# A change to a kernel

A Trainium2 kernel in Tile for eight cores. Each change is traced through the code before it is run; then its result is given, and at the end why.

## The inputs

From the reference program:

~~~python
kernel_name = 'mk_early_fusion_d1_tok_img768_r4_edd465'
~~~

The reference program's inputs, by name, type and shape, before any split over the cores:

~~~text
x: bfloat16 [32, 112, 112, 3]
txt: bfloat16 [32, 32, 192]
L0_tok_gamma: bfloat16 [3840]
L0_tok_beta: bfloat16 [3840]
L0_tok_W: bfloat16 [3840, 192]
L0_tok_b: bfloat16 [192]
L0_attn_w_qkv: bfloat16 [576, 192]
L0_attn_w_proj: bfloat16 [192, 192]
L0_attn_b_proj: bfloat16 [192]
L0_ffn_ln1_g: bfloat16 [192]
L0_ffn_ln1_b: bfloat16 [192]
L0_ffn_qkv_w: bfloat16 [576, 192]
L0_ffn_proj_w: bfloat16 [192, 192]
L0_ffn_proj_b: bfloat16 [192]
L0_ffn_ln2_g: bfloat16 [192]
L0_ffn_ln2_b: bfloat16 [192]
L0_ffn_gate_w: bfloat16 [8, 192]
L0_ffn_gate_b: bfloat16 [8]
L0_ffn_w1: bfloat16 [8, 768, 192]
L0_ffn_b1: bfloat16 [8, 768]
L0_ffn_w2: bfloat16 [8, 192, 768]
L0_ffn_b2: bfloat16 [8, 192]
~~~

## The kernel

This version passes the check below.

~~~python
import concourse.bass as bass
import concourse.tile as tile
from concourse import mybir
F32 = mybir.dt.float32
BF = mybir.dt.bfloat16
HF = mybir.dt.float16
ALU = mybir.AluOpType
ACT = mybir.ActivationFunctionType
AX = mybir.AxisListType
PSUM = bass.MemoryType.PSUM
GROUPS = [list(range(8))]
NT = 108
def input_shard_spec():
    s8 = ("core_a", "core_b", "hbm")
    return {
        "x": (s8, None, None, None),
        "txt": (s8, None, None),
        "L0_ffn_w1": (s8, None, None),
        "L0_ffn_w2": (s8, None, None),
    }
def dram_ap(t, offset, dims):
    base = t[tuple(slice(None) for _ in t.shape)]
    return bass.AP(tensor=base.tensor, offset=base.offset + offset, ap=[list(d) for d in dims])
def kernel(tc, ins, outs):
    nc = tc.nc
    out = outs[0]
    with tc.tile_pool(name="sb", bufs=1) as sb, \
         tc.tile_pool(name="wk", bufs=2) as wk:
        cur = {}
        def psum(**sizes):
            for k_ in reversed(list(cur)):
                cur.pop(k_)[0].__exit__(None, None, None)
            for k_, (n_, b_) in sizes.items():
                g_ = tc.tile_pool(name=f"ps_{k_}", bufs=b_, space=PSUM, reuse_waits="tile")
                cur[k_] = (g_, g_.__enter__(), n_)
        def pt_(k_, dt):
            _, pool, n_ = cur[k_]
            w_ = 512 if dt == F32 else 1024
            return pool.tile([128, w_] if n_ == 1 else [128, n_, w_], dt, name=f"t_{k_}", tag=k_)
        def big(dt=F32):
            return pt_("big", dt)
        def one(dt=F32):
            return pt_("one", dt)
        psum(tp=(1, 3), wp=(1, 3), one=(1, 2))
        xc = sb.tile([28, 7, 16, 48], BF, name="xc")
        xlr = sb.tile([28, 7, 2, 16, 3], BF, name="xlr")
        E = sb.tile([128, 384], BF, name="E")
        gam, bet = ins["L0_tok_gamma"], ins["L0_tok_beta"]
        gb = sb.tile([128, 2, 2, 15], BF, name="gb")
        wt = sb.tile([128, 2, 2880], BF, name="wt")
        wr = sb.tile([112, 2, 192], BF, name="wr")
        gr = sb.tile([112, 2], BF, name="gr")
        tokT = sb.tile([128, 8, 256], BF, name="tokT")
        tv = tokT[:].rearrange("p t (b c) -> p t b c", b=4)
        ones = sb.tile([128, 128], BF, name="ones")
        epst = sb.tile([128, 2], F32, name="epst")
        x = ins["x"]
        W = ins["L0_tok_W"]
        RW = 2880
        SORD = (3, 4, 0, 1, 2)
        EV = mybir.EngineType
        man = tc.manual_schedule()
        man.__enter__()
        def load_x(eng, w):
            eng.dma_start(out=xc[:, w, :, :], in_=dram_ap(x, 48 * w, [[16 * 336, 28], [336, 16], [1, 48]]))
        def load_w(eng, s):
            eng.dma_start(out=wt[:, :, s * 576:s * 576 + 576], in_=dram_ap(W, s * 576, [[RW, 128], [128 * RW, 2], [1, 576]]))
        nc.vector.memset(E[:], 0.0)
        nc.sync.dma_start(out=gb[:, :, 0, :], in_=dram_ap(gam, 0, [[15, 128], [1920, 2], [1, 15]]))
        nc.gpsimd.affine_select(out=E[:, 128:256], in_=E[:, 128:256], compare_op=ALU.not_equal, fill=1.0,
                                base=0, pattern=[[-1, 128]], channel_multiplier=1)
        for w, eng in enumerate((nc.sync, nc.scalar, nc.sync, nc.scalar, nc.sync, nc.scalar, nc.sync)):
            load_x(eng, w)
        nc.gpsimd.memset(wr[:, 1, :], 0.0)
        nc.gpsimd.memset(gr[:], 0.0)
        nc.gpsimd.memset(tv[:, :, :, 49:64], 0.0)
        nc.gpsimd.memset(tokT[:, 7, :], 0.0)
        for s in SORD:
            load_w(nc.gpsimd, s)
        nc.sync.dma_start(out=gb[:, :, 1, :], in_=dram_ap(bet, 0, [[15, 128], [1920, 2], [1, 15]]))
        ring = [(0, 0, 3, 240), (0, 48, 231, 240), (1, 0, 9, 15), (1, 64, 3612, 15)]
        for n, (a, p0, off, st) in enumerate(ring):
            nc.gpsimd.dma_start(out=gr[p0:p0 + 48, a:a + 1], in_=dram_ap(gam, off, [[st, 16], [1, 3], [1, 1]]))
            nc.sync.dma_start(out=wr[p0:p0 + 48, a, :], in_=dram_ap(W, off * 192, [[st * 192, 16], [192, 3], [1, 192]]))
        h = sb.tile([81, 4, 192], F32, name="h")
        nc.gpsimd.dma_start(out=h[49:81, :, :], in_=ins["txt"][:, :, :].rearrange("b t d -> t b d"))
        bt = sb.tile([1, 192], BF, name="bt")
        def row(v):
            return v[:].rearrange("(o d) -> o d", o=1)
        nc.gpsimd.dma_start(out=bt[:], in_=row(ins["L0_tok_b"]))
        wnat = [sb.tile([96, 8, 192], BF, name=f"wnat{a}") for a in range(2)]
        wvp = [sb.tile([97, 2, 384], HF, name=f"wvp{a}") for a in range(2)]
        wqk = [sb.tile([97, 2, 24, 32], HF, name=f"wqk{a}") for a in range(2)]
        pb = sb.tile([97, 2, 192], BF, name="pb")
        def load_wnat(a):
            qn, pn = (("L0_attn_w_qkv", "L0_attn_w_proj"), ("L0_ffn_qkv_w", "L0_ffn_proj_w"))[a]
            nc.sync.dma_start(out=wnat[a][:, 0:6, :], in_=ins[qn][:, :].rearrange("(i p) c -> p i c", p=96))
            nc.sync.dma_start(out=wnat[a][:, 6:8, :], in_=ins[pn][:, :].rearrange("(i p) c -> p i c", p=96))
        load_wnat(0)
        w1n = sb.tile([128, 6, 192], BF, name="w1n")
        nc.sync.dma_start(out=w1n[:], in_=ins["L0_ffn_w1"][0, :, :].rearrange("(i p) c -> p i c", p=128))
        w2n = sb.tile([96, 2, 768], BF, name="w2n")
        nc.sync.dma_start(out=w2n[:], in_=ins["L0_ffn_w2"][0, :, :].rearrange("(i p) c -> p i c", p=96))
        load_wnat(1)
        for a, n in enumerate(("L0_attn_b_proj", "L0_ffn_proj_b")):
            nc.gpsimd.dma_start(out=pb[96:97, a, :], in_=row(ins[n]))
        vec = sb.tile([12, 192], BF, name="vec")
        for i, n in enumerate(("L0_ffn_ln1_g", "L0_ffn_ln1_b", "L0_ffn_ln2_g", "L0_ffn_ln2_b")):
            nc.sync.dma_start(out=vec[i:i + 1, :], in_=row(ins[n]))
        nc.sync.dma_start(out=vec[4:12, :], in_=ins["L0_ffn_gate_w"][:, :])
        b1n = sb.tile([48, 128], BF, name="b1n")
        nc.sync.dma_start(out=b1n[:], in_=ins["L0_ffn_b1"][:, :].rearrange("e (i p) -> (e i) p", p=128))
        gtb = sb.tile([1, 8], BF, name="gtb")
        nc.sync.dma_start(out=gtb[:], in_=row(ins["L0_ffn_gate_b"]))
        b2s = sb.tile([8, 192], BF, name="b2s")
        nc.sync.dma_start(out=b2s[:], in_=ins["L0_ffn_b2"][:, :])
        ident = E[:, 128:256]
        def sh(d):
            return E[:, 128 + d:256 + d]
        nc.vector.memset(ones[:], 1.0)
        nc.vector.memset(epst[:, 0:1], 1e-3)
        nc.vector.memset(epst[:, 1:2], 1e-5)
        nc.vector.memset(xlr[:, 0, 0, :, :], 0.0)
        nc.vector.memset(xlr[:, 6, 1, :, :], 0.0)
        nc.scalar.preload_act_table_set("natural_log_exp_and_others")
        shr = sb.tile([128, 2, 128], BF, name="shr")
        nc.vector.tensor_copy(shr[:, 0, :], sh(1))
        nc.vector.memset(shr[:, 0, 15:128:16], 0.0)
        nc.vector.tensor_copy(shr[:, 1, :], sh(-1))
        nc.vector.memset(shr[:, 1, 0:128:16], 0.0)
        ih = sb.tile([128, 128], HF, name="ih")
        nc.vector.tensor_copy(ih[:], ident)
        q32 = sb.tile([128, 2], F32, name="q32")
        q32b = sb.tile([128, 2], BF, name="q32b")
        for u in range(2):
            nc.vector.tensor_reduce(out=q32[:, u:u + 1], in_=ident[:, u:128:32], axis=AX.X, op=ALU.add)
        nc.vector.tensor_copy(q32b[:], q32[:])
        gbf = sb.tile([128, 2, 15], F32, name="gbf")
        nc.vector.tensor_copy(gbf[:], gb[:, :, 0, :])
        warm = pt_("wp", F32)
        def dummy(k):
            for _ in range(k):
                nc.tensor.matmul(warm[:, 0:384], lhsT=E[:, 0:128], rhs=E[:], start=True, stop=True)
        dummy(2)
        ml_ps = one()
        for j in range(2):
            mm = [ident, shr[:, 0, :], shr[:, 1, :], sh(16), sh(-16), (sh(-112), sh(112))[j]]
            for n, m in enumerate(mm):
                nc.tensor.matmul(ml_ps[:, j:j + 1], lhsT=m, rhs=ones[:, 0:1], start=(n == 0), stop=(n == len(mm) - 1))
        dummy(8)
        mlr = sb.tile([128, 3], BF, name="mlr")
        nc.gpsimd.memset(mlr[:, 2:3], 1.0)
        D = sb.tile([128, 30, 128], HF, name="D")
        Dw = sb.tile([128, 6, 256], HF, name="Dw")
        wide = {}
        tps = [pt_("tp", BF) for _ in range(3)]
        tp2 = tps[2]
        KP = [128] * 6 + [96, 112]
        xcf = xc[:].rearrange("p w r f -> p w (r f)")
        xlf = xlr[:].rearrange("p w a r f -> p w (a r f)")
        tk = tv[:, :, :, 0:49].rearrange("p t b (k w) -> p t b k w", k=7)
        sqT = sb.tile([128, 8, 256], BF, name="sqT")
        def tsrc(P0, P1, t):
            return tps[t // 3][P0:P1, (t % 3) * 196:(t % 3) * 196 + 196].rearrange("p (w b k) -> p b k w", w=7, b=4)
        def tpo(P, t, w):
            return tps[t // 3][0:P, (t % 3) * 196 + w * 28:(t % 3) * 196 + w * 28 + 28]
        def build(n, s, j, c):
            g = gbf[:, j, s * 3 + c:s * 3 + c + 1]
            if (s, j) == (3, 1):
                o, src = Dw[:, c, :], E[:, 16:272]
                wide[(s, j, c)] = (Dw[:, c, 128:256], Dw[:, c, 0:128])
            elif (s, j) == (4, 0):
                o, src = Dw[:, 3 + c, :], E[:, 112:368]
                wide[(s, j, c)] = (Dw[:, 3 + c, 0:128], Dw[:, 3 + c, 128:256])
            else:
                o = D[:, n, :]
                src = (ident, shr[:, 0, :], shr[:, 1, :], sh(16), sh(-16))[s]
                wide[(s, j, c)] = (o, None)
            if n % 3 == 2:
                nc.scalar.activation(out=o, in_=src, func=ACT.Copy, scale=g)
            else:
                nc.vector.tensor_scalar(o, src, g, None, op0=ALU.mult)
        border = [(s, j, c) for s in SORD for j in range(2) for c in range(3)]
        for n in range(0, 21):
            build(n, *border[n])
        nc.vector.tensor_copy(mlr[:, 0:2], ml_ps[:, 0:2])
        nc.vector.tensor_copy(xlr[:, 1:7, 0, :, :], xc[:, 0:6, :, 45:48])
        nc.vector.tensor_copy(xlr[:, 0:6, 1, :, :], xc[:, 1:7, :, 0:3])
        for w in range(7):
            for t in range(6):
                o0 = (t // 3) * 384 + t % 3
                nc.tensor.transpose(tpo(128, t, w), xcf[:, w, o0:o0 + 382:3], ident[0:28, 0:28])
            dummy(2)
        for w in range(7):
            nc.tensor.transpose(tpo(96, 6, w), xlf[:, w, :], ident[0:28, 0:28])
        for w in range(7):
            nc.tensor.transpose(tpo(48, 7, w), xc[:, w, 15, :], ident[0:28, 0:28])
            nc.tensor.transpose(tp2[64:112, 196 + w * 28:224 + w * 28], xc[:, w, 0, :], ident[0:28, 0:28])
        for t in (0, 1, 2):
            nc.vector.tensor_copy(tk[:, t], tsrc(0, 128, t))
        for t in (3, 4, 5):
            nc.scalar.copy(tk[:, t], tsrc(0, 128, t))
        nc.vector.tensor_copy(tk[0:96, 6], tsrc(0, 96, 6))
        nc.vector.tensor_copy(tk[0:48, 7, :, 1:7, :], tsrc(0, 48, 7)[:, :, 0:6, :])
        nc.vector.tensor_copy(tk[64:112, 7, :, 0:6, :], tsrc(64, 112, 7)[:, :, 1:7, :])
        for n in range(21, 30):
            build(n, *border[n])
        nc.scalar.activation(out=sqT[:, 0:3, :], in_=tokT[:, 0:3, :], func=ACT.Square)
        nc.vector.tensor_tensor(out=sqT[:, 3:6, :], in0=tokT[:, 3:6, :], in1=tokT[:, 3:6, :], op=ALU.mult)
        nc.vector.tensor_tensor(out=sqT[0:96, 6, :], in0=tokT[0:96, 6, :], in1=tokT[0:96, 6, :], op=ALU.mult)
        nc.vector.tensor_tensor(out=sqT[0:112, 7, :], in0=tokT[0:112, 7, :], in1=tokT[0:112, 7, :], op=ALU.mult)
        weff = sb.tile([128, 8, 192], HF, name="weff")
        wp = [pt_("wp", F32) for _ in range(3)]
        def wchunk(s, j, c):
            return wt[:, j, s * 576 + c * 192:s * 576 + c * 192 + 192]
        def wpo(j, c):
            t = 3 * j + c
            return wp[t // 2][:, (t % 2) * 192:(t % 2) * 192 + 192]
        grf = sb.tile([112, 2], F32, name="grf")
        nc.gpsimd.tensor_copy(grf[:], gr[:])
        nc.gpsimd.tensor_scalar(weff[0:96, 6, :], wr[0:96, 0, :], grf[0:96, 0:1], None, op0=ALU.mult)
        nc.gpsimd.tensor_scalar(weff[0:112, 7, :], wr[:, 1, :], grf[:, 1:2], None, op0=ALU.mult)
        bw_ps = one()
        cnt = [0]
        def fold(s):
            for j in range(2):
                for c in range(3):
                    m, mx = wide[(s, j, c)]
                    t = 3 * j + c
                    nc.tensor.matmul(wpo(j, c), lhsT=m, rhs=wchunk(s, j, c), start=(s == SORD[0] and t % 2 == 0), stop=(s == SORD[4] and t % 2 == 1))
                    if mx is not None:
                        pend.append((j, c, s, mx))
            if s == SORD[1]:
                for j, c, s_, mx in pend:
                    nc.tensor.matmul(wpo(1 - j, c), lhsT=mx, rhs=wchunk(s_, j, c), start=False, stop=False)
        def bgsum(s):
            if s == SORD[0]:
                nc.tensor.matmul(bw_ps[:, 0:192], lhsT=E[:, 0:128], rhs=wchunk(s, 0, 0), start=True, stop=False)
            for j in range(2):
                for c in range(3):
                    g = cnt[0] % 4
                    cnt[0] += 1
                    nc.tensor.matmul(bw_ps[32 * g:32 * g + 2, 0:192], lhsT=gb[:, j, :, s * 3 + c], rhs=wchunk(s, j, c), start=False, stop=(cnt[0] > 26 and g > 0))
        pend = []
        fold(SORD[0])
        fold(SORD[1])
        bgsum(SORD[0])
        bgsum(SORD[1])
        st_ps = one()
        stv = st_ps[:, 0:4].rearrange("p (i u) -> p i u", i=2)
        fold(SORD[2])
        for i in range(2):
            for u, src in enumerate((tokT, sqT)):
                for t in range(8):
                    nc.tensor.matmul(stv[:, i, u:u + 1], lhsT=src[0:KP[t], t, 128 * i:128 * i + 128], rhs=mlr[0:KP[t], t // 3:t // 3 + 1],
                                     start=(t == 0), stop=(t == 7))
        fold(SORD[3])
        bgsum(SORD[2])
        bgsum(SORD[3])
        fold(SORD[4])
        def rstd(o, v, eps):
            nc.scalar.activation(out=o, in_=v, func=ACT.Ln, bias=eps, scale=1.0)
            return nc.scalar.activation(out=o, in_=o, func=ACT.Exp, scale=-0.5)
        m2 = sb.tile([128, 2, 2], F32, name="m2")
        nc.vector.tensor_scalar(m2[:], stv, 1.0 / 3840, None, op0=ALU.mult)
        pst = sb.tile([128, 4, 2], F32, name="pst")
        nc.vector.tensor_tensor(out=pst[:, 0, :], in0=m2[:, :, 0], in1=m2[:, :, 0], op=ALU.mult)
        nc.vector.tensor_tensor(out=pst[:, 1, :], in0=m2[:, :, 1], in1=pst[:, 0, :], op=ALU.subtract)
        rstd(pst[:, 2, :], pst[:, 1, :], epst[:, 0:1])
        nc.vector.scalar_tensor_tensor(out=pst[:, 3, :], in0=m2[:, :, 0], scalar=-1.0, in1=pst[:, 2, :], op0=ALU.mult, op1=ALU.mult)
        for b in range(3):
            (nc.vector.tensor_copy, nc.scalar.copy, nc.vector.tensor_copy)[b](
                weff[:, 2 * b:2 * b + 2, :], wp[b][:, 0:384].rearrange("p (t d) -> p t d", t=2))
        bgsum(SORD[4])
        nc.tensor.matmul(bw_ps[0:2, 0:192], lhsT=E[0:1, 127:129], rhs=bt[:], start=False, stop=True)
        bw = sb.tile([128, 192], HF, name="bw")
        nc.scalar.copy(bw[:], bw_ps[:, 0:192])
        mps = []
        cw_ps = None
        cbs = sb.tile([128, 192], F32, name="cbs")
        q1 = sb.tile([128, 2, 192], F32, name="q1")
        for i in range(2):
            mp = pt_("tp", F32)
            for t in (6, 7, 0, 1, 2, 3, 4, 5):
                nc.tensor.matmul(mp[:, 0:192], lhsT=tokT[0:KP[t], t, 128 * i:128 * i + 128], rhs=weff[0:KP[t], t, :],
                                 start=(t == 6), stop=(t == 5))
            mps.append(mp)
            if i == 0:
                cw_ps = pt_("tp", F32)
                for u in range(2):
                    nc.tensor.matmul(cw_ps[:, u * 192:u * 192 + 192], lhsT=q32b[:, u:u + 1].to_broadcast([128, 128]), rhs=bw[:], start=True, stop=True)
                nc.scalar.copy(cbs[:], cw_ps[:, 192:384])
                for u in range(2):
                    nc.vector.scalar_tensor_tensor(out=q1[:, u, :], in0=cw_ps[:, 0:192], scalar=pst[:, 3, u:u + 1], in1=cbs[:], op0=ALU.mult, op1=ALU.add)
        for i in range(2):
            for q in range(2):
                r = slice(64 * q, 64 * q + 49)
                nc.vector.scalar_tensor_tensor(out=h[0:49, 2 * i + q, :], in0=mps[i][r, 0:192], scalar=pst[r, 2, i:i + 1], in1=q1[r, i, :],
                                               op0=ALU.mult, op1=ALU.add)
        for a in range(2):
            nc.gpsimd.memset(wqk[a][:], 0.0)
            nc.gpsimd.memset(wqk[a][96:97, 1, 12:24, 16:17], 1.0)
            nc.gpsimd.tensor_copy(wvp[a][96:97, 1, 192:384], pb[96:97, a, :])
        nm = [sb.tile([81, 6, 2, 2, 32], HF, name=f"nm{p}") for p in range(2)]
        for p in range(2):
            nc.gpsimd.memset(nm[p][:], 0.0)
        vaug = sb.tile([81, 4, 12, 17], HF, name="vaug")
        nc.gpsimd.memset(vaug[:], 1.0)
        zT = sb.tile([97, 2, 324], HF, name="zT")
        nc.gpsimd.memset(zT[96:97, :, :], 1.0)
        oT = sb.tile([97, 2, 324], HF, name="oT")
        nc.gpsimd.memset(oT[96:97, :, :], 1.0)
        def wtrans(a, kt, dst, eng):
            for i in range(8):
                nc.tensor.transpose(dst[:, i * 96:(i + 1) * 96], wnat[a][:, i, kt * 96:(kt + 1) * 96], ident[0:96, 0:96])
            eng(wqk[a][0:96, kt, :, 0:16], dst[:, 0:384].rearrange("p (n d) -> p n d", d=16))
            eng(wvp[a][0:96, kt, :], dst[:, 384:768])
        for kt in range(2):
            wtrans(0, kt, pt_("wp", BF)[0:96, 0:768], nc.scalar.copy)
        w1t = sb.tile([128, 1152], BF, name="w1t")
        w2t = sb.tile([128, 1152], BF, name="w2t")
        vT = sb.tile([128, 24], F32, name="vT")
        vTa = sb.tile([96, 24], F32, name="vTa")
        b1T = sb.tile([128, 48], F32, name="b1T")
        gw = sb.tile([128, 2, 8], HF, name="gw")
        w1a = sb.tile([128, 8, 1152], BF, name="w1a")
        w2a = sb.tile([128, 8, 1152], BF, name="w2a")
        def w1trans():
            t_ = one(BF)
            for i in range(6):
                nc.tensor.transpose(t_[:, i * 128:(i + 1) * 128], w1n[:, i, 0:128], ident)
            nc.scalar.copy(w1t[:, 0:768], t_[:, 0:768])
            t_ = one(BF)
            for i in range(6):
                r = 64 * (i % 2)
                nc.tensor.transpose(t_[r:r + 64, (i // 2) * 128:(i // 2) * 128 + 128], w1n[:, i, 128:192], ident)
            nc.scalar.copy(w1t[:, 768:1152], t_[:, 0:384])
        def w2trans(hf):
            t_ = one(BF)
            for i in range(3):
                for d in range(2):
                    nc.tensor.transpose(t_[:, i * 192 + d * 96:i * 192 + (d + 1) * 96],
                                        w2n[:, d, (3 * hf + i) * 128:(3 * hf + i + 1) * 128], ident[0:96, 0:96])
            nc.scalar.copy(w2t[:, 576 * hf:576 * hf + 576], t_[:, 0:576])
        def vtrans():
            vp = one(BF)
            nc.tensor.transpose(vp[:, 0:12], vec[:, 0:128], ident[0:12, 0:12])
            nc.tensor.transpose(vp[0:64, 12:24], vec[:, 128:192], ident[0:12, 0:12])
            nc.tensor.transpose(vp[64:128, 12:24], vec[:, 128:192], ident[0:12, 0:12])
            nc.tensor.transpose(vp[0:96, 24:36], vec[:, 0:96], ident[0:12, 0:12])
            nc.tensor.transpose(vp[0:96, 36:48], vec[:, 96:192], ident[0:12, 0:12])
            nc.tensor.transpose(vp[:, 48:96], b1n[:], ident[0:48, 0:48])
            nc.vector.tensor_copy(vT[:], vp[:, 0:24])
            nc.vector.tensor_copy(vTa[:], vp[0:96, 24:48])
            nc.vector.tensor_copy(b1T[:], vp[:, 48:96])
            nc.vector.tensor_copy(gw[:], vT[:].rearrange("p (u n) -> p u n", u=2)[:, :, 4:12])
        def bcast():
            with tc.collective(replica_groups=GROUPS, shared_outs=[w1a[:], w2a[:]], sems=2) as cc:
                i1 = cc.remote_dma_broadcast_einops(w1a[:], w1t[:], remote_sem=cc.sems[0], repeat="R p f -> S p R f")
                i2 = cc.remote_dma_broadcast_einops(w2a[:], w2t[:], remote_sem=cc.sems[1], repeat="R p f -> S p R f")
                cc.wait_inc(cc.sems[0], i1, acquire=[w1a[:]])
                cc.wait_inc(cc.sems[1], i2, acquire=[w2a[:]])
        psum(S=(2, 2), one=(1, 4))
        h2 = sb.tile([81, 4, 192], F32, name="h2")
        z = sb.tile([81, 4, 192], F32, name="z")
        x2 = sb.tile([81, 4, 192], F32, name="x2")
        acc = sb.tile([81, 4, 192], F32, name="acc")
        accf = sb.tile([NT, 3, 192], F32, name="accf")
        tT = sb.tile([128, 2, 324], HF, name="tT")
        lastx = [None]
        def stats(src, p, nm_):
            mv = sb.tile([81, 2, 2], F32, name=f"mv{nm_}{p}")
            rs = sb.tile([81, 2], F32, name=f"rs{nm_}{p}")
            for q in range(2):
                bs = wk.tile([81, 6], F32, name="bs")
                nc.vector.bn_stats(out=bs[:], in_=src[:, 2 * p + q, :])
                nc.vector.bn_aggr(out=mv[:, q, :], in_=bs[:])
            lastx[0] = rstd(rs[:], mv[:, :, 1], epst[0:81, 1:2])
            return mv, rs
        def attention(a, p, zb, res, dst, g=None, bb=None):
            ps = slice(p * 162, p * 162 + 162)
            zp = one(HF)
            zv = zp[0:96, 0:328].rearrange("p (k n) -> p k n", k=2)
            for q in range(2):
                for kt in range(2):
                    nc.tensor.transpose(zv[:, kt, q * 82:q * 82 + 81], zb[:, q, kt * 96:(kt + 1) * 96], ih[0:81, 0:81])
            zvv = zv.rearrange("p k (q n) -> p k q n", q=2)[:, :, :, 0:81]
            dv = zT[0:96, :, ps].rearrange("p k (q n) -> p k q n", q=2)
            if g is None:
                nc.vector.tensor_copy(dv, zvv)
            else:
                for kt in range(2):
                    nc.vector.tensor_scalar(dv[:, kt], zvv[:, kt], g[kt], bb[kt], op0=ALU.mult, op1=ALU.add)
            yield
            qk = [sb.tile([128, 6, 81], HF, name=f"qk{a}{i}{p}") for i in range(2)]
            for i in (1, 0):
                pq = one()
                for t in range(6):
                    for kt in range(2):
                        K = 96 + kt
                        for q in range(2):
                            nc.tensor.matmul(pq[64 * q:64 * q + 64, t * 81:t * 81 + 81],
                                             lhsT=wqk[a][0:K, kt, i * 12 + 2 * t:i * 12 + 2 * t + 2, :].rearrange("p g d -> p (g d)"),
                                             rhs=zT[0:K, kt, p * 162 + q * 81:p * 162 + q * 81 + 81], start=(kt == 0), stop=(kt == 1))
                nc.scalar.copy(qk[i][:], pq[:, 0:486].rearrange("p (t n) -> p t n", t=6))
            yield
            pv = one()
            for q in range(2):
                for kt in range(2):
                    nc.tensor.matmul(pv[0:81, q * 192:q * 192 + 192], lhsT=zT[0:96, kt, p * 162 + q * 81:p * 162 + q * 81 + 81],
                                     rhs=wvp[a][0:96, kt, 0:192], start=(kt == 0), stop=(kt == 1))
            nc.scalar.copy(vaug[:, 2 * p:2 * p + 2, :, 0:16], pv[0:81, 0:384].rearrange("p (q h d) -> p q h d", q=2, h=12))
            osb = sb.tile([81, 2, 192], HF, name=f"osb{a}{p}")
            yield
            for q in range(2):
                S = pt_("S", F32)
                Sv = S[0:81, :, 0:486]
                for t in range(6):
                    for g_ in range(2):
                        r = slice(64 * q + 32 * g_, 64 * q + 32 * g_ + 32)
                        nc.tensor.matmul(Sv[:, g_, t * 81:t * 81 + 81], lhsT=qk[0][r, t, :], rhs=qk[1][r, t, :], start=True, stop=True)
                nc.vector.tensor_reduce(out=nm[p][:, :, q, :, 16].rearrange("p t g -> p g t"), in_=Sv.rearrange("p g (t n) -> p g t n", t=6),
                                        axis=AX.X, op=ALU.max, negate=True)
                yield
            np_ = one(HF)
            npv = np_[:, 0:492].rearrange("p (t n) -> p t n", t=6)[:, :, 0:81]
            for t in range(6):
                nc.tensor.transpose(npv[:, t, :], nm[p][:, t, :, :, :].rearrange("p q g d -> p (q g d)"), ih[0:81, 0:81])
            qa = wk.tile([128, 6, 81], HF, name="qa")
            nc.vector.tensor_tensor(out=qa[:], in0=qk[0][:], in1=npv, op=ALU.add)
            yield
            pts = []
            for q in range(2):
                ST = pt_("S", F32)
                STv = ST[0:81, :, 0:486]
                for t in range(6):
                    for g_ in range(2):
                        r = slice(64 * q + 32 * g_, 64 * q + 32 * g_ + 32)
                        nc.tensor.matmul(STv[:, g_, t * 81:t * 81 + 81], lhsT=qk[1][r, t, :], rhs=qa[r, t, :], start=True, stop=True)
                pt = wk.tile([81, 2, 486], HF, name="pt", bufs=4)
                nc.scalar.activation(out=pt[:], in_=STv, func=ACT.Exp, scale=0.25)
                pts.append(pt)
                yield
            O = one()
            Ov = O[0:81, 0:408].rearrange("p (q h d) -> p q h d", q=2, h=12)
            for q in range(2):
                for hh in range(12):
                    t, g_ = hh // 2, hh % 2
                    nc.tensor.matmul(Ov[:, q, hh, :], lhsT=pts[q][:, g_, t * 81:t * 81 + 81], rhs=vaug[:, 2 * p + q, hh, :], start=True, stop=True)
            rc = wk.tile([81, 2, 12, 1], F32, name="rc")
            nc.vector.reciprocal(rc[:], Ov[:, :, :, 16:17])
            nc.vector.tensor_tensor(out=osb[:].rearrange("p q (h d) -> p q h d", h=12), in0=Ov[:, :, :, 0:16],
                                    in1=rc[:].to_broadcast([81, 2, 12, 16]), op=ALU.mult)
            yield
            op = one(HF)
            ov = op[0:96, 0:328].rearrange("p (k n) -> p k n", k=2)
            for q in range(2):
                for kt in range(2):
                    nc.tensor.transpose(ov[:, kt, q * 82:q * 82 + 81], osb[:, q, kt * 96:(kt + 1) * 96], ih[0:81, 0:81])
            nc.scalar.copy(oT[0:96, :, ps].rearrange("p k (q n) -> p k q n", q=2), ov.rearrange("p k (q n) -> p k q n", q=2)[:, :, :, 0:81])
            yield
            pp = one()
            for q in range(2):
                for kt in range(2):
                    K = 96 + kt
                    nc.tensor.matmul(pp[0:81, q * 192:q * 192 + 192], lhsT=oT[0:K, kt, p * 162 + q * 81:p * 162 + q * 81 + 81],
                                     rhs=wvp[a][0:K, kt, 192:384], start=(kt == 0), stop=(kt == 1))
            nc.vector.tensor_tensor(out=dst[:, 2 * p:2 * p + 2, :], in0=pp[0:81, 0:384].rearrange("p (q d) -> p q d", q=2), in1=res[:, 2 * p:2 * p + 2, :], op=ALU.add)
            yield
        def wtrans1():
            for kt in range(2):
                t_ = one(BF)
                wtrans(1, kt, t_[0:96, 0:768], nc.scalar.copy)
        def pair(p):
            bs_ = slice(2 * p, 2 * p + 2)
            mv, rs = stats(h, p, "a")
            zb = sb.tile([81, 2, 192], HF, name=f"zb{p}")
            for q in range(2):
                nc.vector.tensor_scalar(zb[:, q, :], h[:, 2 * p + q, :], mv[:, q, 0:1], rs[:, q:q + 1], op0=ALU.subtract, op1=ALU.mult)
            yield
            yield from attention(0, p, zb, h, h2)
            mv, rs = stats(h2, p, "b")
            v1 = sb.tile([81, 3, 2], F32, name=f"v1{p}")
            nc.vector.tensor_tensor(out=v1[:, 0, :], in0=rs[:], in1=rs[:], op=ALU.mult)
            nc.vector.tensor_tensor(out=v1[:, 0, :], in0=v1[:, 0, :], in1=mv[:, :, 1], op=ALU.mult)
            rstd(v1[:, 1, :], v1[:, 0, :], epst[0:81, 1:2])
            nc.vector.tensor_tensor(out=v1[:, 2, :], in0=v1[:, 1, :], in1=rs[:], op=ALU.mult)
            z2 = sb.tile([81, 2, 192], HF, name=f"z2{p}")
            for q in range(2):
                nc.vector.tensor_scalar(z2[:, q, :], h2[:, 2 * p + q, :], mv[:, q, 0:1], v1[:, 2, q:q + 1], op0=ALU.subtract, op1=ALU.mult)
                nc.gpsimd.tensor_scalar(z[:, 2 * p + q, :], h2[:, 2 * p + q, :], mv[:, q, 0:1], rs[:, q:q + 1], op0=ALU.subtract, op1=ALU.mult)
            yield
            yield from attention(1, p, z2, z, x2, [vTa[:, 12 * k:12 * k + 1] for k in range(2)], [vTa[:, 12 * k + 1:12 * k + 2] for k in range(2)])
            mv, rs = stats(x2, p, "c")
            tb = sb.tile([81, 2, 256], HF, name=f"tb{p}")
            for q in range(2):
                nc.vector.tensor_scalar(tb[:, q, 0:192], x2[:, 2 * p + q, :], mv[:, q, 0:1], rs[:, q:q + 1], op0=ALU.subtract, op1=ALU.mult)
                nc.vector.tensor_copy(tb[:, q, 192:256], tb[:, q, 128:192])
            nc.gpsimd.tensor_tensor(out=acc[:, bs_, :], in0=h2[:, bs_, :], in1=x2[:, bs_, :], op=ALU.add)
            yield
            tq = one(HF)
            tqv = tq[:, 0:328].rearrange("p (u n) -> p u n", u=2)
            for q in range(2):
                for u in range(2):
                    nc.tensor.transpose(tqv[:, u, q * 82:q * 82 + 81], tb[:, q, u * 128:u * 128 + 128], ih[0:81, 0:81])
            for u in range(2):
                nc.vector.tensor_scalar(tT[:, u, p * 162:p * 162 + 162].rearrange("p (q n) -> p q n", q=2),
                                        tqv.rearrange("p u (q n) -> p u q n", q=2)[:, u, :, 0:81],
                                        vT[:, 12 * u + 2:12 * u + 3], vT[:, 12 * u + 3:12 * u + 4], op0=ALU.mult, op1=ALU.add)
            yield
        gA, gB = pair(0), pair(1)
        def step(g_):
            try:
                next(g_)
                return True
            except StopIteration:
                return False
        extra = {"w1": w1trans, "w2": lambda: w2trans(0), "w3": lambda: w2trans(1), "bc": bcast, "vt": vtrans, "wt": wtrans1}
        seq = ("A A B A A A B B A B w1 A A A w2 w3 bc vt B A B A A wt B B B A A "
               "B A B A B A A B B A B B A A B A B A A B A B A B B B B B B")
        for tok_ in seq.split():
            if tok_ in extra:
                extra[tok_]()
            else:
                assert step(gA if tok_ == "A" else gB), tok_
        assert not step(gA) and not step(gB)
        for i, (b, t0, t1, p0) in enumerate(((0, 0, 81, 0), (1, 0, 27, 81), (1, 27, 81, 108), (2, 0, 54, 162), (2, 54, 81, 216), (3, 0, 81, 243))):
            nc.sync.dma_start(out=accf[p0 % NT:p0 % NT + t1 - t0, p0 // NT, :], in_=acc[t0:t1, b, :])
        lg = one()
        for i in range(3):
            ts_ = slice(i * NT, i * NT + NT)
            o = lg[0:NT, i * 8:i * 8 + 8]
            nc.tensor.matmul(o, lhsT=tT[:, 0, ts_], rhs=gw[:, 0, :], start=True, stop=False)
            nc.tensor.matmul(o, lhsT=tT[0:64, 1, ts_], rhs=gw[0:64, 1, :], start=False, stop=False)
            nc.tensor.matmul(o, lhsT=ones[0:1, 0:NT], rhs=gtb[:], start=False, stop=True)
        L = sb.tile([NT, 3, 8], F32, name="L")
        m8 = sb.tile([NT, 3, 8], F32, name="m8")
        pr = sb.tile([NT, 3, 3], F32, name="pr")
        mk = sb.tile([NT, 3, 8], F32, name="mk")
        cw = sb.tile([NT, 3, 8], F32, name="cw")
        nc.scalar.preload_act_table_set("gelu_and_others")
        nc.vector.tensor_copy(L[:], lg[0:NT, 0:24].rearrange("p (i e) -> p i e", i=3))
        for i in range(3):
            nc.vector.max(out=m8[:, i, :], in_=L[:, i, :])
        nc.vector.tensor_tensor(out=pr[:, 0, :], in0=m8[:, :, 0], in1=m8[:, :, 1], op=ALU.subtract)
        nc.scalar.activation(out=pr[:, 1, :], in_=pr[:, 0, :], func=ACT.Tanh, scale=0.5)
        nc.vector.tensor_scalar(pr[:, 2, :], pr[:, 1, :], -0.5, 0.5, op0=ALU.mult, op1=ALU.add)
        nc.vector.tensor_tensor(out=mk[:], in0=L[:], in1=m8[:, :, 1:2].to_broadcast([NT, 3, 8]), op=ALU.is_ge)
        nc.vector.tensor_tensor(out=cw[:], in0=L[:], in1=m8[:, :, 0:1].to_broadcast([NT, 3, 8]), op=ALU.is_ge)
        prv = pr[:].rearrange("p k (i o) -> p k i o", o=1)
        nc.vector.tensor_tensor(out=mk[:], in0=mk[:], in1=prv[:, 2].to_broadcast([NT, 3, 8]), op=ALU.mult)
        nc.vector.tensor_tensor(out=cw[:], in0=cw[:], in1=prv[:, 1].to_broadcast([NT, 3, 8]), op=ALU.mult)
        nc.vector.tensor_tensor(out=cw[:], in0=cw[:], in1=mk[:], op=ALU.add)
        cwh = sb.tile([NT, 3, 8], HF, name="cwh")
        nc.vector.tensor_copy(cwh[:], cw[:])
        ob = sb.tile([NT, 576], BF, name="ob")
        psum(hp=(2, 3), one=(1, 2))
        w2v = w2a[:].rearrange("p e (i d) -> p e i d", i=6)
        hts = {}
        def w1_stage(e):
            ht = wk.tile([128, 6, 324], HF, name="ht")
            hps = [pt_("hp", F32) for _ in range(3)]
            for i in range(6):
                nc.tensor.matmul(hps[i // 2][:, i % 2, 0:324], lhsT=w1a[:, e, i * 128:(i + 1) * 128], rhs=tT[:, 0, :], start=True, stop=False)
            for i in range(6):
                r = slice(64 * (i % 2), 64 * (i % 2) + 64)
                nc.tensor.matmul(hps[i // 2][:, i % 2, 0:324], lhsT=w1a[r, e, 768 + (i // 2) * 128:768 + (i // 2) * 128 + 128],
                                 rhs=tT[r, 1, :], start=False, stop=True)
            for i in range(6):
                nc.scalar.activation(out=ht[:, i, :], in_=hps[i // 2][:, i % 2, 0:324], func=ACT.Gelu, bias=b1T[:, e * 6 + i:e * 6 + i + 1])
            hts[e] = ht
        def b2_stage():
            ct = one(HF)
            for i in range(3):
                nc.tensor.transpose(ct[0:8, i * NT:i * NT + NT], cwh[:, i, :], ih[0:NT, 0:NT])
            cT = sb.tile([8, 324], HF, name="cT")
            nc.vector.tensor_copy(cT[:], ct[0:8, 0:324])
            for i in range(3):
                bp = one()
                nc.tensor.matmul(bp[0:NT, 0:192], lhsT=cT[:, i * NT:i * NT + NT], rhs=b2s[:], start=True, stop=True)
                nc.vector.tensor_tensor(out=accf[:, i, :], in0=bp[0:NT, 0:192], in1=accf[:, i, :], op=ALU.add)
        def w2_stage(e):
            ht = hts.pop(e)
            for i in range(3):
                y = one()
                for k_ in range(6):
                    nc.tensor.matmul(y[0:NT, 0:192], lhsT=ht[:, k_, i * NT:i * NT + NT], rhs=w2v[:, e, k_, :], start=(k_ == 0), stop=(k_ == 5))
                dst = accf[:, i, :] if e < 7 else ob[:, i * 192:(i + 1) * 192]
                nc.vector.scalar_tensor_tensor(out=dst, in0=y[0:NT, 0:192], scalar=cw[:, i, e:e + 1], in1=accf[:, i, :], op0=ALU.mult, op1=ALU.add)
        if True:
            w1_stage(0)
            b2_stage()
            for e in range(8):
                if e < 7:
                    w1_stage(e + 1)
                w2_stage(e)
        man.__exit__(None, None, None)
        og = sb.tile([NT, 8, 576], BF, name="og")
        with tc.collective(replica_groups=GROUPS, shared_outs=[og[:]], sems=1) as cc:
            i1 = cc.remote_dma_broadcast_einops(og[:], ob[:], remote_sem=cc.sems[0], repeat="R p f -> S p R f")
            cc.wait_inc(cc.sems[0], i1, acquire=[og[:]])
        ov = out[:, :, :].rearrange("b t d -> (b t) d").rearrange("(r n) d -> n r d", r=8)
        for i in range(3):
            (nc.sync, nc.scalar, nc.sync)[i].dma_start(out=ov[i * NT:i * NT + NT, :, :], in_=og[:, :, i * 192:i * 192 + 192])
        psum()
~~~

## The check

Each version is built for the chip and then run in the instruction-level simulator with its race detector on. The run must end, and the outputs must be finite and agree with the reference within bounds. A version can fail by a data race, a semaphore race, a deadlock, NaN or inf, wrong values, a read of memory that it has not written, or a refusal by the build. The simulator fills memory that was never written with NaN and refuses most reads of bytes that still belong to an earlier tile. Tile gives a tile its slot at its first write; tiles of one tag take their slots in the order in which the code first writes them, while other ready work may be reordered; a deadlock over slots is found when the kernel is built.

## Change 1, to the kernel above

~~~diff
--- before.py
+++ after.py
@@ -360,6 +360,7 @@
                 i2 = cc.remote_dma_broadcast_einops(w2a[:], w2t[:], remote_sem=cc.sems[1], repeat="R p f -> S p R f")
                 cc.wait_inc(cc.sems[0], i1, acquire=[w1a[:]])
                 cc.wait_inc(cc.sems[1], i2, acquire=[w2a[:]])
+        man.__exit__(None, None, None)
         psum(S=(2, 2), one=(1, 4))
         h2 = sb.tile([81, 4, 192], F32, name="h2")
         z = sb.tile([81, 4, 192], F32, name="z")
@@ -516,8 +517,7 @@
             except StopIteration:
                 return False
         extra = {"w1": w1trans, "w2": lambda: w2trans(0), "w3": lambda: w2trans(1), "bc": bcast, "vt": vtrans, "wt": wtrans1}
-        seq = ("A A B A A A B B A B w1 A A A w2 w3 bc vt B A B A A wt B B B A A "
-               "B A B A B A A B B A B B A A B A B A A B A B A B B B B B B")
+        seq = "A " * 26 + "w1 w2 w3 bc vt wt " + "B " * 26
         for tok_ in seq.split():
             if tok_ in extra:
                 extra[tok_]()
@@ -538,7 +538,8 @@
         pr = sb.tile([NT, 3, 3], F32, name="pr")
         mk = sb.tile([NT, 3, 8], F32, name="mk")
         cw = sb.tile([NT, 3, 8], F32, name="cw")
-        nc.scalar.preload_act_table_set("gelu_and_others")
+        with tc.issue_after(lastx[0].ins):
+            nc.scalar.preload_act_table_set("gelu_and_others")
         nc.vector.tensor_copy(L[:], lg[0:NT, 0:24].rearrange("p (i e) -> p i e", i=3))
         for i in range(3):
             nc.vector.max(out=m8[:, i, :], in_=L[:, i, :])
@@ -553,6 +554,8 @@
         nc.vector.tensor_tensor(out=cw[:], in0=cw[:], in1=mk[:], op=ALU.add)
         cwh = sb.tile([NT, 3, 8], HF, name="cwh")
         nc.vector.tensor_copy(cwh[:], cw[:])
+        man = tc.manual_schedule(engines={EV.PE, EV.Activation})
+        man.__enter__()
         ob = sb.tile([NT, 576], BF, name="ob")
         psum(hp=(2, 3), one=(1, 2))
         w2v = w2a[:].rearrange("p e (i d) -> p e i d", i=6)
~~~

### Trace

1. The diff, hunk by hunk.
 - `man.__exit__(None, None, None)` after `bcast`'s definition ends manual ordering before the `psum(S=(2, 2), one=(1, 4))` phase.
 - `seq` becomes 26 A, then `w1 w2 w3 bc vt wt`, then 26 B. It touches tags `S` and `one`, and tiles `vTa`, `vT`, `wqk[1]`, `wvp[1]`, `w1t`, `w2t`, `w1a`, `w2a`.
 - `preload_act_table_set("gelu_and_others")` is put under `tc.issue_after(lastx[0].ins)`.
 - A second `man`, for PE and Activation, opens before `ob`. The existing exit after the expert loop closes it.

2. Manual-schedule pairing. The first `man` is entered near the loads and exited once at the new line. The second is bound to the same name, and the old exit closes it. `EV` is `mybir.EngineType`, defined earlier. The pairing is balanced. In the freed region Tile tracks dependencies in the order the code traces instructions, so that order decides which write a read belongs to.

3. Do 26 steps fit each generator? `attention` yields after zT, after qk, after osb's allocation, twice in the S loop, after qa, twice in the pts loop, after osb, after oT and after the projection: 11. `pair` yields once after zb, 11 times, once after z2, 11 times, once after tb and once after tT: 26. So 26 calls succeed, and `assert not step(gA) and not step(gB)` holds. The old string needs 26 of each as well.

4. PSUM slots with A alone. `S` is `[128, 2, 512]` F32, two banks, with 2 buffers: 4 banks; `one` has 4 buffers: 4 banks, total 8. In each loop trip one S tile is written and read before the next but one is needed. `pt` has 4 buffers and two are live per attention. No PSUM slot is held by a tile whose reader comes only after a later tile, so this shows no cycle.

5. Who writes what A reads, trip by trip?
 - Step 1: `zb` from `h`, written before the generators start.
 - Steps 2–12: attention 0 reads `wqk[0]`, `wvp[0]`, filled by `wtrans(0, kt, ...)` before the phase. With `g` None, `vTa` is unused. Clean.
 - Step 13: `z2` and `z` from `h2`. Clean.
 - Step 14: `attention(1, p, z2, z, x2, [vTa[:, 12 * k:12 * k + 1] ...])` runs `nc.vector.tensor_scalar(dv[:, kt], zvv[:, kt], g[kt], bb[kt], ...)`.

6. Is `vTa` written before step 14? Its only writer is `nc.vector.tensor_copy(vTa[:], vp[0:96, 24:48])` inside `vtrans`, called by token `vt`. In the new string `vt` is the 31st token, and A's step 14 is the 14th. In the old string `A A B A A A B B A B w1 A A A w2 w3 bc vt` put nine A steps before `vt`, so step 14 came after it. Now the read is traced before any write. The later copy is therefore ordered after the read as a write after read, never before it. `vTa` also takes a slot only at its first write, so at the read it holds nothing.

7. Other reads in the same position. Step 15 takes `wqk[1]` in the matmuls: the gpsimd memset of `wqk[a]` gives zeros, so those bytes are written but hold no weights. Step 16 reads `wvp[1][0:96, kt, 0:192]`, whose only writer is `wtrans(1, ...)` through `wt`, the 32nd token; only row 96 of the second half is written earlier. Step 26 reads `vT` columns 2, 3, 14 and 15, again before `vt`. So several tiles share the fault, and `vTa` is met first.

8. B's half: all extras precede it, so its attention 1 finds `vTa`, `wqk[1]` and `wvp[1]` written. Only pair 0 is hurt.

9. Table preload. `lastx[0]` is the Exp returned by `rstd` in the last `stats` call, B's "c". The edge puts the gelu set load after it on the Activation queue. The Trainium skill's ScalarE page says a function missing from the active set gives wrong values without a fault, but that this is normally prevented by a load put before every activation that needs one, so this edge matters for the time of table switches, not for the values. After that Exp, B runs only VectorE, GpSimd and PE work, so the late load is well placed.

10. Broadcast: `bc` follows `w1`, `w2`, `w3`, so `w1t` and `w2t` are full before it. `w1a` is read only in `w1_stage`, after `wait_inc`. Nothing is lost there.

11. Weighing: the read of `vTa` at A's step 14 precedes its sole writer on every schedule, because the later copy is ordered after the read as a write after read. It should appear as a read of never-written memory. A build-time stop over the tile without a slot, or NaN from the fill, are the less likely forms. Wrong values from the zeroed `wqk[1]` would come only later. The forecast is a failure by an unwritten read.

Verdict before the run: it reads memory that it has not written, or goes out of bounds (chance of passing: 2 in 100).

### Result

The version read memory that it had not written, or went out of bounds.

~~~text
concourse.bass_interp.WorkerFailure: Worker process crashed during simulation: 1 (exit code 1), 2 (exit code 1), 3 (exit code 1), 4 (exit code 1), 5 (exit code 1), 6 (exit code 1), 7 (exit code 1), 8 (exit code 1)
Worker 1 raised RuntimeError: Attempt to read data for sbuf tensor vTa_553 (id: 55) accessed memory that's uninitialized
(The other workers' errors are in this exception's `raised`, and on stderr.)
~~~

## Trying a fix

Step 6 found this fault: `vTa_553` in the message is the `vTa` read at A's step 14, with `vt` as token 31. Step 7's reads of `wqk[1]`, `wvp[1]` and `vT` share it. A repair must trace `vt` and `wt` after at most 13 A steps.

~~~diff
--- before.py
+++ after.py
@@ -518,5 +518,5 @@
                 return False
         extra = {"w1": w1trans, "w2": lambda: w2trans(0), "w3": lambda: w2trans(1), "bc": bcast, "vt": vtrans, "wt": wtrans1}
-        seq = "A " * 26 + "w1 w2 w3 bc vt wt " + "B " * 26
+        seq = "A " * 13 + "w1 w2 w3 bc vt wt " + "A " * 13 + "B " * 26
         for tok_ in seq.split():
             if tok_ in extra:
~~~

The 13 leading A steps end after `z2`, so `vTa`, `wqk[1]`, `wvp[1]` and `vT` are written before pair 0 reads them. Each generator still gets 26 steps. The PSUM total stays 8 banks, and no helper holds a `one` tile across a yield. The remaining risk lies in code the first failure hid: the broadcast in a freely ordered region, the placed table load and the second manual schedule. None shows a cycle, so a pass is likely. Chance of passing: 86 in 100.

The patched version passed the check.

The run confirms that with `vt` and `wt` traced before A's step 14 the check passes; the patched version was not run on a chip. The patch cures the fault. The manual exit, the table-load edge, the second manual region and B's 26 steps in one run stay; only A's single run of 26 is split at the helpers. The pass covers those hunks together and proves none alone. The bound stated before the run is one step too strict for `wt`: `vt` must be traced before A's step 14, but `wt` only before A's step 15, the first that reads `wqk[1]`, so up to 14 A steps may precede it.

## Why change 1 failed

The deciding rule comes from how Tile derives dependencies: it takes them from the accesses in the order in which the code traces them, so leaving manual scheduling does not let a later write serve an earlier read. The original string protected these lines by putting nine A steps before `vt` and twelve before `wt`. A chip would be harmed (not run): the code gives layer-norm scale and bias from whatever bytes lie there, and attention weights not yet loaded.

The trace in hindsight. Step 6 decided it, and its counts recount correctly. The result settles the open form in step 11: the build did not refuse the kernel, and the run stopped at the unwritten read before any NaN or wrong value was reported. The message did not reach step 7's further reads (`wqk[1]` at A's step 15, `wvp[1]` at 16, `vT` at 26); in the patched version each is traced after its writer, since `vt` and `wt` follow A's step 13. Step 9's judgement on the table load rests partly on the scheduler's choices, which are not shown, but the patched version keeps that line and passes.

To carry over. When a change reorders interleaved generator steps and setup calls, find for each setup call the first step that reads its output, and check that the call is still traced before that step.
